# A change to a kernel

A Trainium2 kernel in Tile. Each change is traced through the code before it is run; then its result is given, and at the end why.

## The inputs

From the reference program:

~~~python
kernel_name = 'mk_conv_attn_hybrid_d2_conv_nhwc96_2d6478'
~~~

The reference program's inputs, by name, type and shape:

~~~text
x: float32 [32, 56, 56, 96]
L0_conv_Wr: float32 [96, 4]
L0_conv_br: float32 [4]
L0_conv_Wpw: float32 [4, 96, 384]
L0_conv_bpw: float32 [4, 384]
L0_conv_Wdw: float32 [4, 3, 3, 384]
L0_conv_bdw: float32 [4, 384]
L0_conv_Wpwl: float32 [4, 384, 96]
L0_conv_bpwl: float32 [4, 96]
L0_conv_g1: float32 [384]
L0_conv_b1: float32 [384]
L0_conv_m1: float32 [384]
L0_conv_v1: float32 [384]
L0_conv_g2: float32 [384]
L0_conv_b2: float32 [384]
L0_conv_m2: float32 [384]
L0_conv_v2: float32 [384]
L0_conv_g3: float32 [96]
L0_conv_b3: float32 [96]
L0_conv_m3: float32 [96]
L0_conv_v3: float32 [96]
L1_attn_w1: float32 [192, 96]
L1_attn_bn1_gamma: float32 [192]
L1_attn_bn1_beta: float32 [192]
L1_attn_bn1_mean: float32 [192]
L1_attn_bn1_var: float32 [192]
L1_attn_r: float32 [192, 192]
L1_attn_i: float32 [192, 192]
L1_attn_rb: float32 [192]
L1_attn_ib: float32 [192]
L1_attn_w2: float32 [96, 192]
L1_attn_bn2_gamma: float32 [96]
L1_attn_bn2_beta: float32 [96]
L1_attn_bn2_mean: float32 [96]
L1_attn_bn2_var: float32 [96]
L1_ffn_W1: float32 [384, 96]
L1_ffn_b1: float32 [384]
L1_ffn_W2: float32 [96, 384]
L1_ffn_b2: float32 [96]
~~~

## The kernel

This version passes the check below. Parts that the changes do not touch are left out, as marked.

~~~python
from contextlib import ExitStack
import numpy as np
import concourse.bass as bass
import concourse.tile as tile
from concourse import mybir
from concourse._compat import with_exitstack
from concourse.masks import make_identity
F32 = mybir.dt.float32
F16 = mybir.dt.float16
E5M2 = mybir.dt.float8e5
AF = mybir.ActivationFunctionType
ALU = mybir.AluOpType
AX = mybir.AxisListType
NE = 4
C = 96
M = 384
NC3 = M // 128
S = 56
N = S * S
CH = 192
K1 = S // 2 + 1
NQ = S // 2
PA = 4 * K1
KR = 2 * K1
PB = 2 * S
NS = 4
SW = S // NS
SQ = SW // 2
T = SW * S
TH = T // 2
BW = 8
TB = BW * S
G = 4
WAVES = (
# ... lines 35 to 37 left out
ON_VECTOR = (((2, 0, 4),), ((2, 4, 3), (1, 4, 2)))
TURN = {at: q for p in WAVES for wave in p for q, at in enumerate(wave)}
NPE = 2
GK = 8
GROUPS = [(0, 16), (16, 13)]
NKIND = 3
NSTK = 9 * NC3 + 2 * NC3 + 1
NMIX = NSTK + NPE * (G - 1)
EPS_CONV = 1e-3
EPS_ATTN = 1e-5
EPS_LN = 1e-5
ROWS = {}
# ... lines 50 to 56 left out
NROWS = _at
VECS = {}
# ... lines 59 to 66 left out
NVECS = _at
PE, DVE, ACT, POOL, SP = "PE", "DVE", "ACT", "POOL", "SP"
class Stream:
    def __init__(self, name, priority, gen, ready):
        self.name, self.priority, self.gen, self.ready = name, priority, gen, ready
        self.engine, self.after, self.takes = None, (), {}
    def wants(self, asked):
        if isinstance(asked, str):
            asked = (asked,)
        self.engine = asked[0]
        self.after = list(asked[1]) if len(asked) > 1 else []
        takes = asked[2] if len(asked) > 2 else ()
        if isinstance(takes, int):
            takes = ("ps",) * takes
        elif isinstance(takes, str):
            takes = (takes,)
        self.takes = {tag: takes.count(tag) for tag in takes}
class Plan:
    TAIL = {PE: 0.2, DVE: 0.12, ACT: 0.14, POOL: 0.1, SP: 0.0}
    def __init__(self, **buffers):
        self.free = dict.fromkeys((PE, DVE, ACT, POOL, SP), 0.0)
        self.now = self.ready = 0.0
        self.events = {}
        self.streams = []
        self.buffers = {tag: [0.0] * n for tag, n in buffers.items()}
        self.busy = dict.fromkeys(self.free, 0.0)
        self.port = {DVE: (0.0, 0.0), POOL: (0.0, 0.0)}
        self.gap = (0.0, 0.0)
    def tick(self, engine, us, port=False):
        start = max(self.free[engine], self.ready)
        if port:
            lo, hi = self.port[POOL if engine == DVE else DVE]
            if lo <= start < hi:
                start = hi
            self.port[engine] = (start, start + us)
        self.free[engine] = start + us
        self.now = max(self.now, start + us + self.TAIL[engine])
        self.busy[engine] += us
    def done(self, *key, late=0.0):
        self.events[key] = self.now + late
    def release(self, tag="ps", at=None):
        self.buffers[tag].append(self.now if at is None else at)
        self.buffers[tag].sort()
    def release_after(self, n, used):
        used.append(self.now)
        if len(used) == n:
            self.release(at=max(used))
    def idle(self):
        (lo, hi), self.gap = self.gap, (0.0, 0.0)
        return hi - lo
    def spawn(self, name, priority, gen):
        stream = Stream(name, priority, gen, self.now)
        self.streams.append(stream)
        self._advance(stream)
    def _advance(self, stream):
        engine = stream.engine
        try:
            stream.wants(next(stream.gen))
        except StopIteration:
            self.streams.remove(stream)
        same = engine == stream.engine and engine != DVE
        stream.ready = self.free[engine] if same else self.now
    def run(self):
        while self.streams:
            best = None
            for stream in self.streams:
                if any(len(self.buffers[tag]) < n for tag, n in stream.takes.items()):
                    continue
                ready = stream.ready
                missing = False
                for key in stream.after:
                    at = self.events.get(key)
                    if at is None:
                        missing = True
                        break
                    ready = max(ready, at)
                if missing:
                    continue
                for tag, n in stream.takes.items():
                    ready = max(ready, self.buffers[tag][n - 1])
                key = (max(ready, self.free[stream.engine]), stream.priority, ready)
                if best is None or key < best[0]:
                    best = key, ready, stream
            if best is None:
                raise RuntimeError(
                    "no stream can go on: "
                    + "; ".join(
                        f"{s.name} {[k for k in s.after if k not in self.events]} {s.takes}"
                        for s in self.streams
                    )
                )
            _, ready, stream = best
            has = self.free[PE]
            for tag, n in stream.takes.items():
                has = max(has, self.buffers[tag][n - 1])
                del self.buffers[tag][:n]
            self.gap = (has, ready) if stream.engine == PE else (0.0, 0.0)
            self.now = self.ready = ready
            self._advance(stream)
def _size(ap):
    return int(np.prod(ap.shape[1:]))
class Engine:
    def __init__(self, plan, engine, namespace, port=False):
        self.plan, self.engine, self.namespace, self.port = plan, engine, namespace, port
        self.loaded = []
    @property
    def behind(self):
        self.plan.ready = max(self.plan.ready, self.plan.now)
        return self
# ... lines 176 to 223 left out
):
    nc = tc.nc
    NB = x.shape[0]
    plan = None
    cp = ctx.enter_context(tc.tile_pool(name="const", bufs=1))
    psp = ctx.enter_context(tc.tile_pool(name="ps", bufs=4, space=bass.MemoryType.PSUM))
    dram = ctx.enter_context(tc.tile_pool(name="dram", bufs=2, space=bass.MemoryType.DRAM))
    def const(shape, dt, name):
        return cp.tile(shape, dt, tag=name, name=name)
    def psum(name):
        ps = psp.tile([128, 1024], F32, tag="ps", name=name)
        if plan is not None:
            for _ in range(min(40, int((plan.idle() - 0.3) / 0.19))):
                nc.tensor.matmul(ps[:PB, 0:PB], dftb_s, dftb_s, start=True, stop=True)
        return ps
    xpad = [const([C, (S + 2) * S], F32, f"x_{i}") for i in range(min(3, NB))]
    xs = [xpad[b % 3][:, S : S + N] for b in range(NB)]
    for b in range(min(3, NB)):
        nc.gpsimd.memset(xpad[b][:, 0:S], 0.0)
        nc.gpsimd.memset(xpad[b][:, S + N :], 0.0)
    wr_s = const([C, NE], F32, "wr_s")
    nc.sync.dma_start(wr_s, wr)
    nc.sync.dma_start(xs[0], x[0])
    prep = tc.tile_pool(name="prep", bufs=1)
    pp = prep.__enter__()
    row_s = pp.tile([128, NROWS], F32, tag="row_s", name="row_s")
    nc.sync.dma_start(row_s, rows.partition_broadcast(128))
    wpw_s = const([C, NE, M], F32, "wpw_s")
    nc.sync.dma_start(wpw_s, wpw)
    vec_s = const([128, NVECS], F32, "vec_s")
    nc.sync.dma_start(vec_s, vecs)
    stk_s = const([128, NMIX, NE + 1], F32, "stk_s")
    nc.sync.dma_start(stk_s[:, 0:NSTK, 0:NE], stk)
    wpwl_s = const([128, NE, NC3, C], F32, "wpwl_s")
    nc.sync.dma_start(wpwl_s, wpwl)
    w1c = const([C, CH], F32, "w1c")
    nc.sync.dma_start(w1c, w1t)
    dfta_s = const([PB, NQ, PA], F32, "dfta_s")
    nc.sync.dma_start(dfta_s, dfta)
    dftb_s = const([PB, PB], F32, "dftb_s")
    nc.sync.dma_start(dftb_s, dftb)
    w2_s = const([128, NKIND, 2, C], F32, "w2_s")
    nc.gpsimd.memset(w2_s, 0.0)
    nl_s = const([128, 4, NKIND], F32, "nl_s")
    lo = VECS["rd"][0]
    in_vecs = vecs[:, lo : lo + 8].rearrange("p (n h) -> p n h", h=2)
    for kind in range(NKIND):
        at = 128 * kind
        while at < 128 * kind + 128:
            ch, p = at % CH, at - 128 * kind
            h, c = divmod(ch, C)
            n = min(C - c, 128 - p)
            nc.sync.dma_start(w2_s[p : p + n, kind, at // CH, :], w2t[c : c + n, h, :])
            nc.sync.dma_start(nl_s[p : p + n, :, kind], in_vecs[c : c + n, :, h])
            at += n
    dftc_s = const([PB, PB], F32, "dftc_s")
    nc.sync.dma_start(dftc_s, dftc)
    dftd_s = const([PA, NQ, PB], F32, "dftd_s")
    nc.sync.dma_start(dftd_s, dftd)
    ident = const([128, 128], F32, "ident")
    make_identity(nc, ident)
    ident32 = const([128, 32], F32, "ident32")
    nc.vector.tensor_add(ident32, ident[:, 0:32], ident[:, 32:64])
    nc.vector.tensor_add(ident32, ident32, ident[:, 64:96])
    nc.vector.tensor_add(ident32, ident32, ident[:, 96:128])
    ident8 = const([PB, PB], E5M2, "ident8")
    nc.vector.tensor_copy(ident8, ident[:PB, :PB], saturate=False)
    ones = const([C, 128], F32, "ones")
    nc.gpsimd.memset(ones, 1.0)
    eps_ln = const([128, 1], F32, "eps_ln")
    nc.gpsimd.memset(eps_ln, EPS_LN)
    def vec(name):
        lo, hi = VECS[name]
        return vec_s[:, lo:hi]
    def turned(q):
        return (slice(32 * q, 128), slice(0, 128 - 32 * q)), (slice(0, 32 * q), slice(128 - 32 * q, 128))
# ... lines 300 to 304 left out
    nshift = const([128, CH], F32, "nshift")
# ... lines 306 to 312 left out
    def row(name, p=128):
        lo, hi = ROWS[name]
        return row_s[:p, lo:hi]
    def bn_scale(to, gamma, var, eps):
        nc.vector.tensor_scalar_add(to, var, eps)
        nc.scalar.activation(to, to, AF.Sqrt)
        nc.vector.reciprocal(to, to)
        nc.vector.tensor_mul(to, to, gamma)
# ... lines 321 to 324 left out
    s1row = pp.tile([C, M], F32, tag="s1row", name="s1row")
    bn_scale(s1row, row("g1", C), row("v1", C), EPS_CONV)
    s3row = pp.tile([128, C], F32, tag="s3row", name="s3row")
    bn_scale(s3row, row("g3"), row("v3"), EPS_CONV)
    sarow = pp.tile([128, CH], F32, tag="sarow", name="sarow")
    bn_scale(sarow, row("ag"), row("av"), EPS_ATTN)
    scrow = pp.tile([128, C], F32, tag="scrow", name="scrow")
# ... lines 332 to 336 left out
    for kind in range(NKIND):
        for j in range(2):
            nc.vector.tensor_mul(w2_s[:, kind, j, :], w2_s[:, kind, j, :], scrow)
    mean_m = pp.tile([C, C], F32, tag="mean_m", name="mean_m")
    nc.gpsimd.memset(mean_m, 1.0 / C)
    center_m = pp.tile([C, C], F32, tag="center_m", name="center_m")
# ... lines 343 to 350 left out
    for h, (at, n) in enumerate(((0, 128), (128, CH - 128))):
# ... lines 352 to 370 left out
    def bn_shift(to, beta, mean, scale, tag):
        tmp = pp.tile(list(mean.shape), F32, tag=tag, name=tag)
        nc.vector.tensor_mul(tmp, mean, scale)
        nc.vector.tensor_sub(to, beta, tmp)
# ... lines 375 to 381 left out
    for q in range(1, G):
        for to, at in turned(q):
            nc.sync.dma_start(
                stk_s[to, NSTK + NPE * (q - 1) : NSTK + NPE * q, :],
                stk_s[at, 10 * NC3 : 10 * NC3 + NPE, :],
            )
    f1 = pp.tile([C, M], F32, tag="f1", name="f1")
    nc.sync.dma_start(f1, fw1t)
    nc.vector.tensor_copy(fw1, f1, saturate=False)
    f2 = pp.tile([128, NC3, C], F32, tag="f2", name="f2")
    nc.sync.dma_start(f2, fw2t)
    nc.vector.tensor_copy(fw2, f2, saturate=False)
    q1 = pp.tile([128, NC3], E5M2, tag="q1", name="q1")
    nc.vector.tensor_copy(q1, vec("fb1"), saturate=False)
    nc.vector.tensor_copy(fb1, q1)
    q2 = pp.tile([128, 1], E5M2, tag="q2", name="q2")
    nc.vector.tensor_copy(q2, vec("fb2"), saturate=False)
    nc.vector.tensor_copy(fb2, q2)
    prep.__exit__(None, None, None)
    mixp = ctx.enter_context(tc.tile_pool(name="mix", bufs=2))
    sp = ctx.enter_context(tc.tile_pool(name="strip", bufs=1))
    diag = [[const([128, 9, 32], F32, f"diag_{i}_{c}") for c in range(NPE)] for i in range(2)]
    hp = [const([128, G * BW + 2, S + 2], F32, f"hp_{c}") for c in range(NC3)]
    for t in hp:
        nc.gpsimd.memset(t, 0.0)
    g2 = const([PB, max(nk + nk % 2 for _, nk in GROUPS), CH], F32, "g2")
    nc.gpsimd.memset(g2, 0.0)
    h2 = [const([128, G * TB], F32, f"h2_{c}") for c in range(NC3)]
    def slots(ps, p, n, width, used):
        return ps[:p, 0 : n * width].rearrange("p (n w) -> p n w", w=width)[:, :, 0:used]
    def halves(ps, p, n=TH):
        return slots(ps, p, 2, 512, n)
    def as_halves(ap):
        return ap.rearrange("p (j t) -> p j t", j=2)
    plan = Plan(ps=4, mir=2, zo=1, h16=4)
    V, W, A, P, Q = (
        Engine(plan, DVE, nc.vector), Engine(plan, DVE, nc.vector, True), Engine(plan, ACT, nc.scalar),
        Engine(plan, POOL, nc.gpsimd), Engine(plan, SP, nc.sync),
    )
    def mm(to, lhsT, rhs, start=True, stop=True, share=1):
        n, m = _size(to), _size(lhsT)
        if rhs.dtype == F32:
            us = 2 * max(0.00084 * n + 0.004, 0.00088 * m)
        else:
            us = 0.00042 * n + 0.004
        plan.tick(PE, us / share)
        nc.tensor.matmul(to, lhsT, rhs, start=start, stop=stop)
    def transpose(to, ap, eye):
        plan.tick(PE, 0.083)
        nc.tensor.transpose(to, ap, eye)
    def arrives(nbytes, *key):
        plan.done(*key, late=1.4 + nbytes / 220e3)
    mixed, small_of, wk2s, gds, yds, zs = {}, {}, {}, {}, {}, {}
    def loads():
        for b in range(NB):
            yield SP, [("out", b - 3, s) for s in range(NS) if b >= 3]
            if b:
                Q.dma_start(xs[b], x[b])
            arrives(4 * C * N if b else 0, "x", b)
    def mixing():
        for b in range(NB):
            yield DVE, [("x", b)] + [("x1", b - 2, s) for s in range(NS) if b >= 2]
            pooled = mixp.tile([C, 1], F32, tag="pooled", name=f"pooled_{b}")
            V.tensor_reduce(pooled, xs[b], AX.X, ALU.add)
            pool_b = mixp.tile([C, 128], F32, tag="pool_b", name=f"pool_b_{b}")
            V.behind.tensor_scalar(pool_b, ones, pooled, 1.0 / N, ALU.mult, ALU.mult)
            rw = mixp.tile([128, NE + 1], F32, tag="rw", name=f"rw_{b}")
            yield POOL
            P.memset(rw[:, NE : NE + 1], 1.0)
            yield PE, (), 1
            ps = psum(f"ps_rw_{b}")
            mm(ps[:, 0:NE], pool_b, wr_s)
            yield DVE
            V.tensor_add(rw[:, 0:NE], ps[:, 0:NE], br_s)
            plan.release()
            yield ACT
            A.activation(rw[:, 0:NE], rw[:, 0:NE], AF.Sigmoid)
            yield DVE
            wk = mixp.tile([C, M], F32, tag="wk", name=f"wk_{b}")
            V.tensor_scalar_mul(wk, wpw_s[:, 0, :], rw[:C, 0:1])
            for e in range(1, NE):
                W.behind.scalar_tensor_tensor(wk, wpw_s[:, e, :], rw[:C, e : e + 1], wk, ALU.mult, ALU.add)
            yield DVE
            by = rw.rearrange("p (k e) -> p k e", k=1)
            prod = mixp.tile([128, NMIX, NE + 1], F32, tag="prod", name=f"prod_{b}", bufs=1)
            W.tensor_mul(prod, stk_s, by.to_broadcast([128, NMIX, NE + 1]))
            small = mixp.tile([128, NMIX], F32, tag="small", name=f"small_{b}")
            V.behind.tensor_reduce(small, prod, AX.X, ALU.add)
            mixed[b] = wk
            small_of[b] = small
            plan.done("wk", b)
            for c in range(NPE):
                plan.spawn("diagonals", 3, diagonals(b, c))
            yield DVE
            wk2 = mixp.tile([128, NC3, C], F32, tag="wk2", name=f"wk2_{b}")
            V.tensor_scalar_mul(wk2, wpwl_s[:, 0], rw[:, 0:1])
            for e in range(1, NE):
                W.behind.scalar_tensor_tensor(wk2, wpwl_s[:, e], rw[:, e : e + 1], wk2, ALU.mult, ALU.add)
            yield SP
            wk2s[b] = [wk2]
            for q in range(1, G):
                wk2q = mixp.tile([128, NPE, C], F32, tag=f"wk2_{q}", name=f"wk2_{b}_{q}")
                for to, at in turned(q):
                    Q.dma_start(wk2q[to], wk2[at, 0:NPE])
                wk2s[b].append(wk2q)
            arrives(4 * 3 * 128 * NPE * C, "wk2", b)
    def diagonals(b, c):
        yield POOL, [("dwt", b - 2, 1, 0)] * (b >= 2)
        taps = small_of[b][:, 9 * c : 9 * c + 9].rearrange("p (t k) -> p t k", k=1)
        P.tensor_mul(
            diag[b % 2][c],
            ident32.rearrange("p (k j) -> p k j", k=1).to_broadcast([128, 9, 32]),
            taps.to_broadcast([128, 9, 32]),
        )
        plan.done("diag", b, c)
    def parts_of_all():
        for b in range(NB):
            for p in range(2):
                yield b, p, ((b, 0) if p else (b - 1, 1)) if (b, p) != (0, 0) else None
    def readers(b, p, c):
        on_pe = [("dwt", b, p, i) for i, w in enumerate(WAVES[p]) if c in [at[0] for at in w]]
        return on_pe + [("dwv", b, p, c)] * (c in [at[0] for at in ON_VECTOR[p]])
    def expansion():
        for b, p, before in parts_of_all():
            xb = xpad[b % 3]
            for c in (2, 0, 1):
                for part, (at, ns) in enumerate((((0, (9, 9)), (18, (8, 8))), ((0, (8, 8)), (16, (9,))))[p]):
                    yield PE, [("wk", b)] + (readers(*before, c) if before else []), 1
                    wk = mixed[b]
                    ps = psum(f"ps_pw_{b}_{p}_{c}_{part}")
                    for j, n in enumerate(ns):
                        lo = (G * BW * p + at + j * n) * S
                        mm(
                            ps[:, 512 * j : 512 * j + n * S],
                            wk[:, 128 * c : 128 * c + 128],
                            xb[:, lo : lo + n * S],
                        )
                    plan.spawn("evac pw", 5, expanded(b, p, c, part, at, ns, ps))
            plan.done("exp", b, p)
    def expanded(b, p, c, part, at, ns, ps):
        yield ACT
        k, n = len(ns), ns[0]
        A.activation(
            hp[c][:, at : at + k * n, 1 : S + 1].rearrange("p (j w) h -> p j w h", j=k),
            slots(ps, 128, k, 512, n * S).rearrange("p j (w h) -> p j w h", h=S),
            AF.Relu,
            bias=small_of[b][:, 9 * NC3 + c : 9 * NC3 + c + 1],
        )
        plan.release()
        if part == p:
            yield POOL
            P.memset(hp[c][:, 25 * p, :], 0.0)
        plan.done("hp", b, p, c, part)
    def convolved_tensor():
        for b, p, before in parts_of_all():
            for i, wave in enumerate(WAVES[p]):
                needs = [("prj", *before)] if before else []
                for c in {c for c, _ in wave}:
                    needs += [("hp", b, p, c, 0), ("hp", b, p, c, 1), ("diag", b, c)]
                yield PE, needs, 2
                ps = [psum(f"ps_dw_{b}_{p}_{i}_{u}") for u in range(2)]
                for t in range(9):
                    w, h = divmod(t, 3)
                    for q, (c, k) in enumerate(wave):
                        for g in range(G):
                            at = slice(32 * g, 32 * g + 32)
                            to = 32 * ((g + q) % G)
                            bank = 512 * (q % 2)
                            lo = BW * (k % G) + w
                            mm(
                                ps[q // 2][to : to + 32, bank : bank + TB],
                                diag[b % 2][c][at, t, :],
                                hp[c][at, lo : lo + BW, h : h + S],
                                start=(t == 0),
                                stop=(t == 8),
                                share=12.7,
                            )
                plan.tick(PE, 0.4)
                plan.done("dwt", b, p, i)
                plan.spawn("evac dw", 0, convolved(b, p, i, wave, ps))
    def convolved(b, p, i, wave, ps):
        for q, (c, k) in enumerate(wave):
            yield ACT
            at = NSTK + NPE * (q - 1) + c if q else 10 * NC3 + c
            A.activation(
                h2[c][:, TB * (k % G) : TB * (k % G) + TB],
                ps[q // 2][:, 512 * (q % 2) : 512 * (q % 2) + TB],
                AF.Relu,
                bias=small_of[b][:, at : at + 1],
            )
            if q % 2:
                plan.release()
        plan.done("h2t", b, p, i)
    def convolved_vector():
        for b, p, before in parts_of_all():
            for c, k0, nk in ON_VECTOR[p]:
                at = k0 % G
                to = h2[c][:, TB * at : TB * (at + nk)]
                to3 = to.rearrange("p (w h) -> p w h", h=S)
                needs = [("hp", b, p, c, 0), ("hp", b, p, c, 1)]
                if before:
                    needs.append(("prj", *before))
                for t in range(9):
                    yield (ACT if t == 0 else DVE), needs
                    small = small_of[b]
                    w, h = divmod(t, 3)
                    seen = hp[c][:, BW * at + w : BW * (at + nk) + w, h : h + S]
                    weight = small[:, 9 * c + t : 9 * c + t + 1]
                    if t == 0:
                        A.activation(to3, seen, AF.Copy, scale=weight)
                    else:
                        W.scalar_tensor_tensor(to3, seen, weight, to3, ALU.mult, ALU.add)
                plan.done("dwv", b, p, c)
                yield ACT
                k = 10 * NC3 + c
                A.activation(to, to, AF.Relu, bias=small[:, k : k + 1])
                plan.done("h2v", b, p, c)
    def projection():
        for b, p, _ in parts_of_all():
            needs = [("h2t", b, p, i) for i in range(len(WAVES[p]))] + [("wk2", b)]
            needs += [("h2v", b, p, c) for c, *_ in ON_VECTOR[p]]
            for s, blocks in (((0, (0, 1)), (1, (2, 3))), ((2, (4, 5)), (3, (6,))))[p]:
                yield PE, needs + [("exp", b, 1)] * (s == 1), 1
                ps = psum(f"ps_pwl_{b}_{s}")
                for c in range(NC3):
                    for j, k in enumerate(blocks):
                        at = TB * (k % G)
                        mm(
                            ps[:C, 512 * j : 512 * j + TB],
                            wk2s[b][TURN.get((c, k), 0)][:, c, :],
                            h2[c][:, at : at + TB],
                            start=(c == 0),
                            stop=(c == NC3 - 1),
                        )
                plan.spawn("evac prj", 3, projected(b, s, blocks, ps))
            plan.done("prj", b, p)
    def projected(b, s, blocks, ps):
        yield DVE
        n = len(blocks)
        strip = xs[b][:, blocks[0] * TB : (blocks[-1] + 1) * TB].rearrange("p (j t) -> p j t", j=n)
        V.scalar_tensor_tensor(
            strip, slots(ps, C, n, 512, TB), small_of[b][:C, NSTK - 1 : NSTK], strip,
            ALU.add, ALU.add,
        )
        plan.release()
        plan.done("x1", b, s)
    def moments(name, xt, s, who, out, kept=None):
        ps = psum(f"ps_t_{name}")
        for q in range(SQ):
            at = s * T + PB * q
            transpose(ps[:PB, 128 * q : 128 * q + C], xt[:, at : at + PB], ident[:C, :C])
        seen = slots(ps, PB, SQ, 128, C)
        if kept is not None:
            yield ACT
            A.copy(kept, seen)
            plan.release()
            seen = kept
        yield DVE
        st = sp.tile([PB, SQ, 6], F32, tag=f"st_{who}", name=f"st_{name}")
        for q in range(SQ):
            V.bn_stats(st[:, q, :], seen[:, q, :])
        if kept is None:
            plan.release()
        dm = sp.tile([PB, 2, SQ], F32, tag=f"dm_{who}", name=f"dm_{name}")
        d, v = dm[:, 0, :], dm[:, 1, :]
        W.behind.tensor_sub(d, st[:, :, 1], st[:, :, 4])
        W.tensor_add(v, st[:, :, 2], st[:, :, 5])
        W.behind.scalar_tensor_tensor(d, d, C / 4.0, d, ALU.mult, ALU.mult)
        W.behind.tensor_add(v, v, d)
        yield ACT
        rstd = sp.tile([PB, SQ], F32, tag=f"rstd_{who}", name=f"rstd_{name}")
        A.activation(rstd, v, AF.Sqrt, bias=eps_ln[:PB], scale=1.0 / C)
        yield DVE
        V.reciprocal(rstd, rstd)
        out[:] = st, rstd
    def forward(parity):
        for b in range(NB):
            for s in range(parity, NS, 2):
                yield PE, [("x1", b, s)] + [("g2 read", b - 2)] * (b >= 2), 1
                if b not in gds:
                    gds[b] = dram.tile([PA, NQ, CH], F32, tag="gd", name=f"gd_{b}")
                xt, gd, got = xs[b], gds[b], []
                yield from moments(f"a_{b}_{s}", xt, s, f"a{parity}", got)
                rstd = got[1]
                for q0, nq in ((0, 4), (4, 3)):
                    yield PE, (), 1
                    ps = psum(f"ps_w1_{b}_{s}_{q0}")
                    for q in range(nq):
                        at = s * T + PB * (q0 + q)
                        mm(ps[:PB, 256 * q : 256 * q + CH], xt[:, at : at + PB], w1c)
                    yield DVE
                    ha = sp.tile([PB, 4, CH], F32, tag=f"ha{parity}", name=f"ha_{b}_{s}_{q0}")
                    for q in range(nq):
                        V.scalar_tensor_tensor(
                            ha[:, q, :],
                            ps[:PB, 256 * q : 256 * q + CH],
                            rstd[:, q0 + q : q0 + q + 1],
                            nshift[:PB],
                            ALU.mult,
                            ALU.max,
                        )
                    plan.release()
                    yield PE, (), 1
                    ps = psum(f"ps_a_{b}_{s}_{q0}")
                    for q in range(nq):
                        mm(ps[:PA, 256 * q : 256 * q + CH], dfta_s[:, s * SQ + q0 + q, :], ha[:, q, :])
                    yield ACT
                    g = sp.tile([PA, 4, CH], F32, tag=f"g{parity}", name=f"g_{b}_{s}_{q0}")
                    A.copy(g[:, 0:nq, :], slots(ps, PA, nq, 256, CH))
                    plan.release()
                    yield SP
                    at = s * SQ + q0
                    Q.dma_start(gd[0:PB, at : at + nq, :], g[0:PB, 0:nq, :])
                    Q.dma_start(gd[PB:PA, at : at + nq, :], g[PB:PA, 0:nq, :])
                arrives(4 * PA * 4 * CH, "g", b, s)
    def frequency_loads():
        n = 0
        for b in range(NB):
            for i, (k0, nk) in enumerate(GROUPS):
                yield SP, [("g", b, s) for s in range(NS)] + [("g2", n - 1)] * (n >= 1)
                Q.dma_start(
                    g2[:, 0:nk, :],
                    gds[b][4 * k0 : 4 * (k0 + nk)].rearrange("(k a) q m -> (a q) k m", a=4),
                )
                arrives(4 * PB * nk * CH, "g2 here", n)
                n += 1
            plan.done("g2 read", b)
    def frequencies():
        n = 0
        flat = g2.rearrange("p k m -> p (k m)")
        for b in range(NB):
            for i, (k0, nk) in enumerate(GROUPS):
                for kind in range(NKIND):
                    yield PE, [("g2 here", n)] + [("z read", n - 1)] * (n >= 1), 1
                    ps = psum(f"ps_b_{b}_{k0}_{kind}")
                    size = (nk + (kind < 2)) // 2
                    for j in range(size):
                        at = 2 * CH * j + 128 * kind
                        mm(ps[:, 128 * j : 128 * j + PB], flat[:, at : at + 128], dftb_s)
                    plan.spawn("nonlinearity", 3, nonlinearity(n, b, k0, size, kind, ps))
                plan.done("g2", n)
                plan.spawn("spectrum", 4, spectrum(n, b, i, k0, nk))
                n += 1
    def nonlinearity(n, b, k0, nk, kind, ps):
        rd, idg, rb, ib = (nl_s[:, j, kind : kind + 1] for j in range(4))
        nr = nrd[:, kind : kind + 1]
        re = slots(ps, 128, nk, 128, S)
        im = ps[:, 0 : nk * 128].rearrange("p (n w) -> p n w", w=128)[:, :, S:PB]
        yield ACT
        zt = sp.tile([128, GK, PB], F32, tag=f"z_{kind}", name=f"z_{b}_{k0}_{kind}")
        zs[n, kind] = zt
        zr, zi = zt[:, 0:nk, 0:S], zt[:, 0:nk, S:PB]
        A.activation(zi, re, AF.Identity, scale=idg, bias=ib)
        first = k0 == 0 and kind < 2
        if first:
            A.activation(zr, re, AF.Identity, scale=rd, bias=rb)
            yield DVE
            n0 = CH - 128 if kind else 128
            at0 = zt[:n0, 0, 0 : S + 1 : S]
            V.tensor_add(at0, at0, dc[:n0, kind, :])
        yield ACT, (), "mir"
        used = []
        m = sp.tile([128, GK, PB], F32, tag="mir", name=f"mir_{b}_{k0}_{kind}", bufs=2)
        mr, mi = m[:, 0:nk, 0:S], m[:, 0:nk, S:PB]
        plan.spawn("imaginary parts", 1, imaginary_parts(n, kind, im, zi, mi, rd, nr, used))
        if not first:
            A.activation(zr, re, AF.Identity, scale=rd, bias=rb)
        A.activation(mr, im, AF.Abs, scale=idg)
        plan.release_after(2, used)
        yield POOL
        P.tensor_add(mr, mr, zr)
        yield ACT, [("im", n, kind)]
        A.activation(m[:, 0:nk, :], m[:, 0:nk, :], AF.Relu)
        yield DVE
        W.scalar_tensor_tensor(zr, zr, 2.0, mr, ALU.mult, ALU.max)
        W.scalar_tensor_tensor(zi, zi, 0.0, mi, ALU.max, ALU.subtract)
        plan.release("mir")
        plan.done("z", n, kind)
    def imaginary_parts(n, kind, im, zi, mi, rd, nr, used):
        yield DVE
        V.scalar_tensor_tensor(mi, im, nr, zi, ALU.mult, ALU.add)
        V.behind.scalar_tensor_tensor(zi, im, rd, zi, ALU.mult, ALU.add)
        plan.release_after(2, used)
        plan.done("im", n, kind)
    def spectrum(n, b, i, k0, nk):
        for at in range(0, nk, GK):
            some = min(GK, nk - at)
            needs = [("z", n, kind) for kind in range(NKIND)] + [("y", n - 1)] * (n >= 1)
            yield PE, needs + [("yt read", b - 2, s) for s in range(NS) if b >= 2], 1
            if b not in yds:
                yds[b] = dram.tile([PA, NQ, C], F32, tag="yd", name=f"yd_{b}")
            ps = psum(f"ps_w2_{b}_{k0}_{at}")
            for k in range(0, some, 2):
                w, j = min(2, some - k), (at + k) // 2
                to = slots(ps, PB, GK, 128, C)[:, k : k + w, :]
                used = 128 if w == 2 else CH - 128
                mm(to, zs[n, 1][:used, j, :], w2_s[:used, 1, 0:w, :], stop=False)
                for u in range(w):
                    mm(to[:, u, :], zs[n, 2 * u][:, j, :], w2_s[:, 2 * u, u, :], start=False, stop=u == w - 1)
            if at + some == nk:
                plan.done("z read", n)
            yield ACT, (), "zo"
            zo = sp.tile([PB, GK, C], F32, tag="zo", name=f"zo_{b}_{k0}_{at}")
            A.copy(zo[:, 0:some, :], slots(ps, PB, some, 128, C))
            plan.release()
            yield PE, (), 1
            ps = psum(f"ps_c_{b}_{k0}_{at}")
            for a in range(0, some, 4):
                e = min(a + 4, some)
                mm(
                    ps[:PB, 128 * a : 128 * e].rearrange("p (n w) -> p n w", w=128)[:, :, 0:C],
                    dftc_s,
                    zo[:, a:e, :],
                )
            yield DVE
            V.tensor_copy(zo[:, 0:some, :], slots(ps, PB, some, 128, C))
            plan.release()
            if at + some == nk:
                plan.done("y", n)
            yield SP
            k = k0 + at
            Q.dma_start(
                yds[b][4 * k : 4 * (k + some)].rearrange("(k a) q m -> (a q) k m", a=4), zo[:, 0:some, :]
            )
            plan.release("zo", plan.now + 2.6)
        arrives(4 * PB * GK * C, "yd", b, i)
    def inverse(parity):
        for b in range(NB):
            for s in range(parity, NS, 2):
                yield SP, [("yd", b, i) for i in range(len(GROUPS))]
                yt = sp.tile([PA, SQ, C], F32, tag=f"yt{parity}", name=f"yt_{b}_{s}")
# ... lines 813 to 824 left out
                V.scalar_tensor_tensor(
                    strip3, slots(ps, C, SQ, 128, PB), cb[:C], strip3, ALU.add, ALU.add
                )
                plan.release()
                yield PE, (), 1
                got = []
                nt = yt[0:PB]
                yield from moments(f"f_{b}_{s}", xs[b], s, f"f{parity}", got, nt)
                st, rstd = got
                nm = sp.tile([PB, SQ], F32, tag=f"nm{parity}", name=f"nm_{b}_{s}")
                W.tensor_add(nm, st[:, :, 1], st[:, :, 4])
                W.behind.scalar_tensor_tensor(nm, nm, -0.5, rstd, ALU.mult, ALU.mult)
                yield ACT
                nt8 = sp.tile([PB, SQ, C], E5M2, tag=f"nt8{parity}", name=f"nt8_{b}_{s}")
                for q in range(SQ):
                    A.activation(
                        nt8[:, q, :], nt[:, q, :], AF.Identity, scale=rstd[:, q : q + 1],
# ... lines 842 to 848 left out
                n = sp.tile([C, T], E5M2, tag=f"n8{parity}", name=f"n8_{b}_{s}")
# ... lines 850 to 855 left out
                for c in range(NC3):
                    yield PE, (), 1
                    ps = psum(f"ps_f1_{b}_{s}_{c}")
                    for j in range(2):
                        mm(
                            ps[:, 512 * j : 512 * j + TH],
                            fw1[:, 128 * c : 128 * c + 128],
                            n[:, j * TH : j * TH + TH],
                        )
                    plan.spawn("hidden", 0, hidden(parity, b, s, c, ps, h8))
                yield PE, [("h8", b, s, c) for c in range(NC3)], 1
                ps = psum(f"ps_f2_{b}_{s}")
                for c in range(NC3):
                    for j in range(2):
                        mm(
                            ps[:C, 512 * j : 512 * j + TH],
                            fw2[:, c, :],
# ... lines 873 to 877 left out
                y16 = sp.tile([128, T], F16, tag="h16", name=f"y16_{b}_{s}", bufs=4)[:C]
# ... lines 879 to 888 left out
    def hidden(parity, b, s, c, ps, h8):
        yield ACT, (), "h16"
        h16 = sp.tile([128, T], F16, tag="h16", name=f"h16_{b}_{s}_{c}", bufs=4)
        A.copy(as_halves(h16), halves(ps, 128))
        plan.release()
        yield DVE
        V.tensor_scalar(h16, h16, fb1[:, c : c + 1], 0.0, ALU.add, ALU.max)
        yield POOL
        h = sp.tile([128, T], E5M2, tag=f"h8{parity}_{c}", name=f"h8_{b}_{s}_{c}")
        P.tensor_copy(h, h16, saturate=False)
        plan.release("h16")
        h8[c] = h
        plan.done("h8", b, s, c)
    with tc.manual_schedule():
        for name, priority, stream in (
            ("loads", 0, loads()), ("mixing", 5, mixing()), ("inverse", 3, inverse(0)),
            ("inverse", 0, inverse(1)), ("frequency loads", 4, frequency_loads()),
            ("frequencies", 3, frequencies()), ("forward", 2, forward(0)),
            ("forward", 1, forward(1)), ("projection", 7, projection()),
            ("vector", 8, convolved_vector()), ("tensor", 6, convolved_tensor()),
            ("expansion", 9, expansion()),
        ):
            plan.spawn(name, priority, stream)
        plan.run()
def _dft_constants():
# ... lines 914 to 943 left out
def _lay_out(i):
    def chunks(v):
        v = np.asarray(v)
        return np.moveaxis(v.reshape((NC3, 128) + v.shape[1:]), 0, 1)
    def padded(v):
        o = np.zeros((128, 1), np.float32)
        o[:C, 0] = v
        return o
    def two(v):
        o = np.zeros((128, 2), np.float32)
        o[:C] = np.asarray(v).reshape(2, C).T
        return o
    i = {k: np.asarray(v) for k, v in i.items()}
    L, A, F = "L0_conv_", "L1_attn_", "L1_ffn_"
# ... lines 958 to 993 left out
def kernel(**inputs):
# ... lines 995 to 999 left out
    args = [
        nc.dram_tensor(k, v.shape, mybir.dt.from_np(v.dtype), kind="ExternalInput").ap()
        for k, v in arrays.items()
    ]
    args.append(nc.dram_tensor("out_0_dram", (nb, C, N), F32, kind="ExternalOutput").ap())
# ... lines 1005 to 1007 left out
    got = r.results[0]["out_0_dram"]
    return np.ascontiguousarray(got.reshape(nb, C, S, S).transpose(0, 3, 2, 1))
~~~

## The check

Each version is built for the chip and then run in the instruction-level simulator with its race detector on. The run must end, and the outputs must be finite and agree with the reference within bounds. A version can fail by a data race, a semaphore race, a deadlock, NaN or inf, wrong values, a read of memory that it has not written, or a refusal by the build. The simulator fills memory that was never written with NaN and refuses most reads of bytes that still belong to an earlier tile. Tile gives a tile its slot at its first write; tiles of one tag take their slots in the order in which the code first writes them, while other ready work may be reordered; a deadlock over slots is found when the kernel is built.

## Change 1, to the kernel above

~~~diff
--- before.py
+++ after.py
@@ -21,11 +21,13 @@
 K1 = S // 2 + 1
 NQ = S // 2
 PA = 4 * K1
+SP64 = 64
 KR = 2 * K1
 PB = 2 * S
 NS = 4
 SW = S // NS
 SQ = SW // 2
+FWD = [(0, 8), (8, 8), (16, 8), (24, 4)]
 T = SW * S
 TH = T // 2
 BW = 8
@@ -244,6 +246,7 @@
     wr_s = const([C, NE], F32, "wr_s")
     nc.sync.dma_start(wr_s, wr)
     nc.sync.dma_start(xs[0], x[0])
+    mixp = ctx.enter_context(tc.tile_pool(name="mix", bufs=2))
     prep = tc.tile_pool(name="prep", bufs=1)
     pp = prep.__enter__()
     row_s = pp.tile([128, NROWS], F32, tag="row_s", name="row_s")
@@ -258,10 +261,16 @@
     nc.sync.dma_start(wpwl_s, wpwl)
     w1c = const([C, CH], F32, "w1c")
     nc.sync.dma_start(w1c, w1t)
-    dfta_s = const([PB, NQ, PA], F32, "dfta_s")
-    nc.sync.dma_start(dfta_s, dfta)
     dftb_s = const([PB, PB], F32, "dftb_s")
-    nc.sync.dma_start(dftb_s, dftb)
+    for c in range(2):
+        for i in range(2):
+            for odd in range(2):
+                to, at = NQ * (2 * c + i) + odd, NQ * (2 * (c ^ odd) + i) + odd
+                nc.scalar.dma_start(dftb_s[to : to + NQ - odd : 2, :], dftb[at : at + NQ - odd : 2, :])
+    f1 = pp.tile([C, M], F32, tag="f1", name="f1")
+    nc.sync.dma_start(f1, fw1t)
+    f2 = pp.tile([128, NC3, C], F32, tag="f2", name="f2")
+    nc.sync.dma_start(f2, fw2t)
     w2_s = const([128, NKIND, 2, C], F32, "w2_s")
     nc.gpsimd.memset(w2_s, 0.0)
     nl_s = const([128, 4, NKIND], F32, "nl_s")
@@ -273,19 +282,20 @@
             ch, p = at % CH, at - 128 * kind
             h, c = divmod(ch, C)
             n = min(C - c, 128 - p)
-            nc.sync.dma_start(w2_s[p : p + n, kind, at // CH, :], w2t[c : c + n, h, :])
-            nc.sync.dma_start(nl_s[p : p + n, :, kind], in_vecs[c : c + n, :, h])
+            nc.scalar.dma_start(w2_s[p : p + n, kind, at // CH, :], w2t[c : c + n, h, :])
+            nc.scalar.dma_start(nl_s[p : p + n, :, kind], in_vecs[c : c + n, :, h])
             at += n
-    dftc_s = const([PB, PB], F32, "dftc_s")
-    nc.sync.dma_start(dftc_s, dftc)
-    dftd_s = const([PA, NQ, PB], F32, "dftd_s")
-    nc.sync.dma_start(dftd_s, dftd)
     ident = const([128, 128], F32, "ident")
     make_identity(nc, ident)
     ident32 = const([128, 32], F32, "ident32")
     nc.vector.tensor_add(ident32, ident[:, 0:32], ident[:, 32:64])
     nc.vector.tensor_add(ident32, ident32, ident[:, 64:96])
     nc.vector.tensor_add(ident32, ident32, ident[:, 96:128])
+    spread = const([PB, 2 * SP64], F32, "spread")
+    nc.gpsimd.memset(spread, 0.0)
+    for r in range(2):
+        at = SP64 * r + 8
+        nc.vector.tensor_copy(spread[:, at : at + S], ident[:PB, S * r : S * r + S])
     ident8 = const([PB, PB], E5M2, "ident8")
     nc.vector.tensor_copy(ident8, ident[:PB, :PB], saturate=False)
     ones = const([C, 128], F32, "ones")
@@ -385,11 +395,22 @@
                 stk_s[to, NSTK + NPE * (q - 1) : NSTK + NPE * q, :],
                 stk_s[at, 10 * NC3 : 10 * NC3 + NPE, :],
             )
-    f1 = pp.tile([C, M], F32, tag="f1", name="f1")
-    nc.sync.dma_start(f1, fw1t)
+    dfta_all = pp.tile([128, NQ, PA], F32, tag="dfta_all", name="dfta_all")
+    nc.gpsimd.memset(dfta_all, 0.0)
+    for r in range(2):
+        nc.sync.dma_start(dfta_all[SP64 * r + 8 : SP64 * r + SP64], dfta[S * r : S * r + S])
+    dfta_s = const([128, NQ, KR], F32, "dfta_s")
+    for r in range(2):
+        at = slice(SP64 * r, SP64 * r + SP64)
+        nc.gpsimd.tensor_copy(
+            dfta_s[at].rearrange("p q (k i) -> p q k i", i=2),
+            dfta_all[at].rearrange("p q (k r i) -> p q k r i", r=2, i=2)[:, :, :, r, :],
+        )
+    dftc_s = const([PB, PB], F32, "dftc_s")
+    nc.sync.dma_start(dftc_s, dftc)
+    dftd_s = const([PA, NQ, PB], F32, "dftd_s")
+    nc.sync.dma_start(dftd_s, dftd)
     nc.vector.tensor_copy(fw1, f1, saturate=False)
-    f2 = pp.tile([128, NC3, C], F32, tag="f2", name="f2")
-    nc.sync.dma_start(f2, fw2t)
     nc.vector.tensor_copy(fw2, f2, saturate=False)
     q1 = pp.tile([128, NC3], E5M2, tag="q1", name="q1")
     nc.vector.tensor_copy(q1, vec("fb1"), saturate=False)
@@ -398,7 +419,6 @@
     nc.vector.tensor_copy(q2, vec("fb2"), saturate=False)
     nc.vector.tensor_copy(fb2, q2)
     prep.__exit__(None, None, None)
-    mixp = ctx.enter_context(tc.tile_pool(name="mix", bufs=2))
     sp = ctx.enter_context(tc.tile_pool(name="strip", bufs=1))
     diag = [[const([128, 9, 32], F32, f"diag_{i}_{c}") for c in range(NPE)] for i in range(2)]
     hp = [const([128, G * BW + 2, S + 2], F32, f"hp_{c}") for c in range(NC3)]
@@ -516,7 +536,7 @@
                             wk[:, 128 * c : 128 * c + 128],
                             xb[:, lo : lo + n * S],
                         )
-                    plan.spawn("evac pw", 5, expanded(b, p, c, part, at, ns, ps))
+                    plan.spawn("evac pw", 6, expanded(b, p, c, part, at, ns, ps))
             plan.done("exp", b, p)
     def expanded(b, p, c, part, at, ns, ps):
         yield ACT
@@ -558,7 +578,7 @@
                             )
                 plan.tick(PE, 0.4)
                 plan.done("dwt", b, p, i)
-                plan.spawn("evac dw", 0, convolved(b, p, i, wave, ps))
+                plan.spawn("evac dw", 3, convolved(b, p, i, wave, ps))
     def convolved(b, p, i, wave, ps):
         for q, (c, k) in enumerate(wave):
             yield ACT
@@ -613,7 +633,7 @@
                             start=(c == 0),
                             stop=(c == NC3 - 1),
                         )
-                plan.spawn("evac prj", 3, projected(b, s, blocks, ps))
+                plan.spawn("evac prj", 0, projected(b, s, blocks, ps))
             plan.done("prj", b, p)
     def projected(b, s, blocks, ps):
         yield DVE
@@ -625,32 +645,38 @@
         )
         plan.release()
         plan.done("x1", b, s)
-    def moments(name, xt, s, who, out, kept=None):
+    def moments(name, xt, lo, n, who, out, kept=None):
         ps = psum(f"ps_t_{name}")
-        for q in range(SQ):
-            at = s * T + PB * q
+        for q in range(n):
+            at = PB * (lo + q)
             transpose(ps[:PB, 128 * q : 128 * q + C], xt[:, at : at + PB], ident[:C, :C])
-        seen = slots(ps, PB, SQ, 128, C)
+        seen = slots(ps, PB, n, 128, C)
         if kept is not None:
             yield ACT
             A.copy(kept, seen)
             plan.release()
             seen = kept
         yield DVE
-        st = sp.tile([PB, SQ, 6], F32, tag=f"st_{who}", name=f"st_{name}")
-        for q in range(SQ):
+        st = sp.tile([PB, 8, 6], F32, tag=f"st_{who}", name=f"st_{name}")[:, 0:n]
+        for q in range(n):
             V.bn_stats(st[:, q, :], seen[:, q, :])
-        if kept is None:
-            plan.release()
-        dm = sp.tile([PB, 2, SQ], F32, tag=f"dm_{who}", name=f"dm_{name}")
+        dm = sp.tile([PB, 2, 8], F32, tag=f"dm_{who}", name=f"dm_{name}")[:, :, 0:n]
         d, v = dm[:, 0, :], dm[:, 1, :]
         W.behind.tensor_sub(d, st[:, :, 1], st[:, :, 4])
         W.tensor_add(v, st[:, :, 2], st[:, :, 5])
         W.behind.scalar_tensor_tensor(d, d, C / 4.0, d, ALU.mult, ALU.mult)
         W.behind.tensor_add(v, v, d)
+        np_ = PB
+        if kept is None:
+            yield PE
+            np_ = 2 * SP64
+            mm(ps[:, C : C + n], spread, v)
+            v = ps[:, C : C + n]
         yield ACT
-        rstd = sp.tile([PB, SQ], F32, tag=f"rstd_{who}", name=f"rstd_{name}")
-        A.activation(rstd, v, AF.Sqrt, bias=eps_ln[:PB], scale=1.0 / C)
+        rstd = sp.tile([np_, 8], F32, tag=f"rstd_{who}", name=f"rstd_{name}")[:, 0:n]
+        A.activation(rstd, v, AF.Sqrt, bias=eps_ln[:np_], scale=1.0 / C)
+        if kept is None:
+            plan.release()
         yield DVE
         V.reciprocal(rstd, rstd)
         out[:] = st, rstd
@@ -659,50 +685,72 @@
             for s in range(parity, NS, 2):
                 yield PE, [("x1", b, s)] + [("g2 read", b - 2)] * (b >= 2), 1
                 if b not in gds:
-                    gds[b] = dram.tile([PA, NQ, CH], F32, tag="gd", name=f"gd_{b}")
-                xt, gd, got = xs[b], gds[b], []
-                yield from moments(f"a_{b}_{s}", xt, s, f"a{parity}", got)
+                    gds[b] = dram.tile([2, KR, NQ, CH], F32, tag="gd", name=f"gd_{b}")
+                gd, got = gds[b], []
+                lo, n = FWD[s]
+                yield from moments(f"a_{b}_{s}", xs[b], lo, n, f"a{parity}", got)
                 rstd = got[1]
-                for q0, nq in ((0, 4), (4, 3)):
+                for q0 in range(0, n, 4):
                     yield PE, (), 1
                     ps = psum(f"ps_w1_{b}_{s}_{q0}")
-                    for q in range(nq):
-                        at = s * T + PB * (q0 + q)
-                        mm(ps[:PB, 256 * q : 256 * q + CH], xt[:, at : at + PB], w1c)
+                    for q in range(4):
+                        for r in range(2):
+                            at = S + PB * (lo + q0 + q) + S * r - 8
+                            mm(
+                                ps[SP64 * r : SP64 * r + SP64, 256 * q : 256 * q + CH],
+                                xpad[b % 3][:, at : at + SP64],
+                                w1c,
+                                share=2,
+                            )
                     yield DVE
-                    ha = sp.tile([PB, 4, CH], F32, tag=f"ha{parity}", name=f"ha_{b}_{s}_{q0}")
-                    for q in range(nq):
+                    ha = sp.tile([128, 4, CH], F32, tag=f"ha{parity}", name=f"ha_{b}_{s}_{q0}")
+                    for q in range(4):
                         V.scalar_tensor_tensor(
                             ha[:, q, :],
-                            ps[:PB, 256 * q : 256 * q + CH],
+                            ps[:, 256 * q : 256 * q + CH],
                             rstd[:, q0 + q : q0 + q + 1],
-                            nshift[:PB],
+                            nshift,
                             ALU.mult,
                             ALU.max,
                         )
                     plan.release()
                     yield PE, (), 1
                     ps = psum(f"ps_a_{b}_{s}_{q0}")
-                    for q in range(nq):
-                        mm(ps[:PA, 256 * q : 256 * q + CH], dfta_s[:, s * SQ + q0 + q, :], ha[:, q, :])
+                    for q in range(0, 4, 2):
+                        for odd in range(2):
+                            for r in range(2):
+                                c = r ^ odd
+                                at = slice(SP64 * r, SP64 * r + SP64)
+                                to = 512 * odd + 128 * q
+                                mm(
+                                    ps[SP64 * c : SP64 * c + KR, to : to + CH],
+                                    dfta_s[at, lo + q0 + q + odd, :],
+                                    ha[at, q + odd, :],
+                                    share=3.3,
+                                )
                     yield ACT
-                    g = sp.tile([PA, 4, CH], F32, tag=f"g{parity}", name=f"g_{b}_{s}_{q0}")
-                    A.copy(g[:, 0:nq, :], slots(ps, PA, nq, 256, CH))
+                    g = sp.tile([128, 4, CH], F32, tag=f"g{parity}", name=f"g_{b}_{s}_{q0}")
+                    np_ = SP64 + KR
+                    A.copy(
+                        g[:np_].rearrange("p (j o) m -> p o j m", o=2),
+                        ps[:np_].rearrange("p (o j w) -> p o j w", o=2, j=2)[:, :, :, 0:CH],
+                    )
                     plan.release()
                     yield SP
-                    at = s * SQ + q0
-                    Q.dma_start(gd[0:PB, at : at + nq, :], g[0:PB, 0:nq, :])
-                    Q.dma_start(gd[PB:PA, at : at + nq, :], g[PB:PA, 0:nq, :])
-                arrives(4 * PA * 4 * CH, "g", b, s)
+                    at = lo + q0
+                    for c in range(2):
+                        Q.dma_start(gd[c, :, at : at + 4, :], g[SP64 * c : SP64 * c + KR])
+                arrives(8 * KR * 4 * CH, "g", b, s)
     def frequency_loads():
         n = 0
         for b in range(NB):
             for i, (k0, nk) in enumerate(GROUPS):
                 yield SP, [("g", b, s) for s in range(NS)] + [("g2", n - 1)] * (n >= 1)
-                Q.dma_start(
-                    g2[:, 0:nk, :],
-                    gds[b][4 * k0 : 4 * (k0 + nk)].rearrange("(k a) q m -> (a q) k m", a=4),
-                )
+                for c in range(2):
+                    Q.dma_start(
+                        g2[S * c : S * c + S, 0:nk, :],
+                        gds[b][c, 2 * k0 : 2 * (k0 + nk)].rearrange("(k i) q m -> (i q) k m", i=2),
+                    )
                 arrives(4 * PB * nk * CH, "g2 here", n)
                 n += 1
             plan.done("g2 read", b)
@@ -718,9 +766,9 @@
                     for j in range(size):
                         at = 2 * CH * j + 128 * kind
                         mm(ps[:, 128 * j : 128 * j + PB], flat[:, at : at + 128], dftb_s)
-                    plan.spawn("nonlinearity", 3, nonlinearity(n, b, k0, size, kind, ps))
+                    plan.spawn("nonlinearity", 1, nonlinearity(n, b, k0, size, kind, ps))
                 plan.done("g2", n)
-                plan.spawn("spectrum", 4, spectrum(n, b, i, k0, nk))
+                plan.spawn("spectrum", 2, spectrum(n, b, i, k0, nk))
                 n += 1
     def nonlinearity(n, b, k0, nk, kind, ps):
         rd, idg, rb, ib = (nl_s[:, j, kind : kind + 1] for j in range(4))
@@ -829,7 +877,7 @@
                 yield PE, (), 1
                 got = []
                 nt = yt[0:PB]
-                yield from moments(f"f_{b}_{s}", xs[b], s, f"f{parity}", got, nt)
+                yield from moments(f"f_{b}_{s}", xs[b], q0, SQ, f"f{parity}", got, nt)
                 st, rstd = got
                 nm = sp.tile([PB, SQ], F32, tag=f"nm{parity}", name=f"nm_{b}_{s}")
                 W.tensor_add(nm, st[:, :, 1], st[:, :, 4])
@@ -862,7 +910,7 @@
                             fw1[:, 128 * c : 128 * c + 128],
                             n[:, j * TH : j * TH + TH],
                         )
-                    plan.spawn("hidden", 0, hidden(parity, b, s, c, ps, h8))
+                    plan.spawn("hidden", 3, hidden(parity, b, s, c, ps, h8))
                 yield PE, [("h8", b, s, c) for c in range(NC3)], 1
                 ps = psum(f"ps_f2_{b}_{s}")
                 for c in range(NC3):
@@ -901,12 +949,12 @@
         plan.done("h8", b, s, c)
     with tc.manual_schedule():
         for name, priority, stream in (
-            ("loads", 0, loads()), ("mixing", 5, mixing()), ("inverse", 3, inverse(0)),
-            ("inverse", 0, inverse(1)), ("frequency loads", 4, frequency_loads()),
-            ("frequencies", 3, frequencies()), ("forward", 2, forward(0)),
-            ("forward", 1, forward(1)), ("projection", 7, projection()),
-            ("vector", 8, convolved_vector()), ("tensor", 6, convolved_tensor()),
-            ("expansion", 9, expansion()),
+            ("loads", 0, loads()), ("mixing", 7, mixing()), ("inverse", 2, inverse(0)),
+            ("inverse", 2, inverse(1)), ("frequency loads", 5, frequency_loads()),
+            ("frequencies", 3, frequencies()), ("forward", 3, forward(0)),
+            ("forward", 3, forward(1)), ("projection", 5, projection()),
+            ("vector", 4, convolved_vector()), ("tensor", 5, convolved_tensor()),
+            ("expansion", 6, expansion()),
         ):
             plan.spawn(name, priority, stream)
         plan.run()
~~~

### Trace

1. Hunks in order.
- Constants: `SP64 = 64`, `FWD` pairs (lo, n) in units of PB = 112 columns.
- `mixp` opens before `prep`, so both pools are live together.
- `dfta_s` load removed; `dftb_s` [112,112] is filled by eight `nc.scalar.dma_start` calls with a partition step of 2; `f1`, `f2` loads move up.
- `w2_s`, `nl_s` loads move to the ACT queue; `dftc_s`, `dftd_s` loads move down; new `spread` [112,128].
- New `dfta_all` [128,28,116] in `prep`; `dfta_s` becomes [128,28,58].
- Priorities change in several spawns and in the final list.
- `moments` takes `lo, n`; new matmul into `ps[:, C : C + n]`; later `plan.release()`.
- `forward`: 64-wide column tiles for w1, row and column tiles for the DFT, `gd` becomes [2,58,28,192].
- `frequency_loads`: two DMAs into `g2` halves.
- `inverse` passes `q0, SQ`.

2. `dftb_s` fill, NQ = 28. c=0,i=0,odd=0: `to` 0, rows 0:28:2, 14 rows. odd=1: `to` 1, rows 1:28:2, 14 rows, source `at` = 57, rows 57:84:2. c=1,i=1,odd=1: `to` 85, rows 85:112:2, source 29:56:2. All 112 rows are written once, and both sides count 14. Is a step of 2 in dim 0 legal? The one-row step rule is stated for compute engines; for DMA the warning concerns later dims stepping partitions. For a stepped dim 0 of a DMA the Trainium skill does not say. This stays open.

3. Layout through the DFT. Old PA index is (k, r, i), confirmed by `"p q (k r i) -> p q k r i"`. Old `g2` rows: (r i q). New: result of row half r for column pair q+odd lands at partitions 64c with `c = r ^ odd`; `lo + q0 + q` is even (0, 8, 16, 24 plus 0, 4, plus 0, 2), so odd equals the parity of the global q. `g2` row (c, i, q) holds r = c ^ odd, and `dftb_s` row NQ(2c+i)+q takes `dftb` row NQ(2(c^odd)+i)+q. These agree. Dropping the other r half assumes `dfta` is block-diagonal in r; `_dft_constants` is left out. The dummy matmul in `psum` uses `dftb_s` with `start=True` and is overwritten.

4. `A.copy` of `g`. PSUM column `to = 512*odd + 128*q`, q = 0, 2 gives j offset 0, 256; the view `(o j w)` has w = 256. `g` slot 2j+o equals q+odd. It reads partitions 0:122, but the matmuls write 0:58 and 64:122. Are partitions 58..63 unwritten? In this tile, yes, unless the dummy matmul ran on columns 0:112. They may carry NaN or an earlier tile's bytes. The values go to `g[58:64]`, which `g[SP64*c : SP64*c + KR]` never stores. The read itself of partitions 58..63 may be refused as bytes of an earlier tile: a possible G. All four "ps" slots have been used by earlier tiles, so those bytes do belong to an earlier tile.

5. Row tiles and banks. For q=0: (odd0,r0) bank 0, partitions 0:58, row tile 0; (odd0,r1) bank 0, partitions 64:122, row tile 64; (odd1,r0) bank 1, 64:122; (odd1,r1) bank 1, 0:58. For q=2 the same bank × quadrant is hit by the same row tile each time. Measured collisions need one bank × quadrant; two row tiles do share a bank on different quadrants, as in `convolved_tensor`, where `to = 32*((g+q)%G)` also gives each row tile its own quadrant. Per quadrant no clash arises.

6. `spread` and `rstd`. `spread[p, 64r+8+j] = ident[p, 56r+j]`, so output row 64r+8+j takes v[56r+j]; other rows get 0, `rstd` = 1/sqrt(eps), finite. The matmul writes columns 96:104 on 128 partitions, outside `seen` (128q..128q+95), after `bn_stats` through the chain to `v`. The ACT read covers exactly what was written. `dfta_all` rows 0:8 and 64:72 are memset to zero, so junk rows are multiplied by 0 and need only be finite.

7. w1 reads of `xpad`. `at = S + PB*(lo+q0+q) + S*r - 8`. First: 48..112, the front pad is memset. Last: lo 24, q 3, r 1: 56+3024+56-8 = 3128..3192 of 3248. In bounds. The w1 tile is fully written on 128 partitions for columns 256q..256q+192.

8. Does strip s wait for every column it reads? The wait is only `("x1", b, s)`. `projected` covers xs columns s=0: 0..896, s=1: 896..1792, s=2: 1792..2688, s=3: 2688..3136, which match FWD × 112 exactly. The 8 columns before a strip are junk rows: whether projected yet or not, they are finite. Tile orders them against `projected` by program order. Does `inverse` overwrite them early? It waits on "yd", after all "g". Closed by that chain. Reload of `xs[b]` waits on `("out", b-3, s)`.

9. `inverse` passes `q0`; its definition is in the left-out lines 813 to 824, so its value is not judged. `nt = yt[0:PB]` is [112,7,96], matching `seen` for n = 7. `st[:, 0:n]` views are read only where written.

10. SBUF during `prep`. Const tiles allocated: xpad 3×12992 = 38976; wpw 6144; stk 40×5×4 = 800; wpwl 4608; w2_s 2304; dfta_s 6496; dftd 12544; hp 3×34×58×4 = 23664; g2 12288; h2 3×7168 = 21504; diag 4608; small ones near 5000: about 139 KB. `dfta_s` halves, saving 6496 B. `mixp` is about 11 KB; `prep` gains 12992 B but NROWS is left out, so that total cannot be formed. `sp` growth is at most 24 B per tag; `ha`, `g` keep 3072 B per partition.

11. PSUM accounting. In `moments` with `kept is None` the slot is held across `yield PE` without a take and released once after the Sqrt. One take, one release; at most two forward streams hold a slot while needing none further, so no cycle forms there. Evacuation streams take no "ps". "mir" is taken while holding ps, and released without needing ps.

12. `frequency_loads`. `gds[b][c, 2*k0 : 2*(k0+nk)]`, last group 32..58 of KR = 58; `(i q)` gives 56 rows into `g2[56c:56c+56]`. `gd` is written for q 0..27 by 0,4,…,24, all k. Merging `(i q)` is legal: i stride 28×192 equals 28 q strides.

13. Engine operands. `nc.gpsimd.tensor_copy` starts at partition 0 or 64 after a Pool memset and DMAs, with Tile's dependencies. `nshift` is [128,192]; its writer is left out, including whether rows 112..127 are written. `eps_ln` is memset on 128 rows.

14. Weighing. Layouts, indices and waits close. The remaining items: the stepped-partition DMA (open, would be H at build), and the `A.copy` over `ps[:np_]`. No DFT matmul writes partitions 58..63 of `ps_a` across banks 0 and 1 in that tile; `ps[SP64*c : SP64*c+KR]` stops at 58, and the slot held an earlier tile. That read occurs on every schedule, at the first forward strip, and the simulator refuses most reads of bytes belonging to an earlier tile. The forecast is a refused read there, with a pass possible if PSUM ownership is tracked more coarsely than by partition.

Verdict before the run: it reads memory that it has not written, or goes out of bounds (chance of passing: 36 in 100).

### Result

The version read memory that it had not written, or went out of bounds.

~~~text
RuntimeError: Attempt to read data for psum tensor ps_a_0_0_0_1032 (id: 28) accessed memory that's potentially conflicting with
  - ps_dw_0_1_0_0_831 (line 236, id: 24)
~~~

## Trying a fix

Steps 4 and 14 found it. The read of `ps_a_0_0_0` meets bytes of `ps_dw_0_1_0_0` because the copy spans `SP64 + KR` = 122 partitions, including the unwritten 58 to 63. One copy per written half is needed, matching the stores, and leaves the matmul layout intact.

~~~diff
--- before.py
+++ after.py
@@ -731,9 +731,10 @@
                     yield ACT
                     g = sp.tile([128, 4, CH], F32, tag=f"g{parity}", name=f"g_{b}_{s}_{q0}")
-                    np_ = SP64 + KR
-                    A.copy(
-                        g[:np_].rearrange("p (j o) m -> p o j m", o=2),
-                        ps[:np_].rearrange("p (o j w) -> p o j w", o=2, j=2)[:, :, :, 0:CH],
-                    )
+                    for c in range(2):
+                        half = slice(SP64 * c, SP64 * c + KR)
+                        A.copy(
+                            g[half].rearrange("p (j o) m -> p o j m", o=2),
+                            ps[half].rearrange("p (o j w) -> p o j w", o=2, j=2)[:, :, :, 0:CH],
+                        )
                     plan.release()
                     yield SP
~~~

The copies read partitions 0 to 57 and 64 to 121, exactly the rows that the DFT matmuls write, and columns 0 to 191 of each 256-wide slot. The DMAs store the same rows of `g`, so its gap is never read. No tile grows and the slot is still released once, after both copies. What remains is a fault that the refusal hid: the left-out writer of `nshift` on rows 112 to 127, or wrong values in the new layout. A pass is likely. Chance of passing: 80 in 100.

The patched version passed the check.

The run confirms that the refused read is gone; it was not run on a chip. Splitting the copy removes the refused read: both copies read only rows that the DFT matmuls write, and no order is added. The rows that are stored are the same as before, so the patch quiets the check and mends nothing in the outputs. The evacuation gives up its single ACT instruction for two; the matmul layout, `dfta_s` and the stores stay. The forecast's `nshift` risk was a guess at left-out lines. The pass tests the change's hunks together and proves none alone.

## Why change 1 failed

The deciding rule is the check's: most reads of bytes that still belong to an earlier tile are refused, this copy's among them, even where the values read are never stored. Before the change the evacuation read `slots(ps, PA, nq, 256, CH)`, whose partitions and columns are exactly those that the `ps[:PA, ...]` matmuls wrote, so there was no gap to read.

The code settles that only the checker objects: the stale bytes go to `g[58:64]`, and `g[SP64 * c : SP64 * c + KR]` never stores them.

The trace in hindsight. The forecast was right, and its deciding steps 4 and 14 hold. Two side remarks are off: step 3 says that the dummy matmul's output is overwritten, which does not hold on partitions 58..63 of `ps_a`, as step 4 itself allows; and step 10's "about 11 KB" for `mixp` counts to about 12 KB from the printed tiles. The result settles step 14's doubt: ownership is tracked finely enough to refuse six partitions. The patched version keeps the stepped-partition DMA into `dftb_s` (step 2), so the build accepts it. Its pass also clears, for the check, the doubts over `q0` (step 9), SBUF space (step 10), `nshift` rows 112..127 (step 13) and the block structure of `dfta` (step 3), all of which rested on left-out lines. Step 4's claim that all four slots were used earlier was asserted, not counted; the message confirms it for this slot.

To carry over. When matmul outputs are split into column tiles narrower than their spacing (58 rows at partitions 0 and 64), compare the partition range of the single evacuating read with the union of the ranges written, and look for the gap between tiles.
